# A change to a kernel

A Trainium2 kernel in raw Bass. Each change is traced through the code before it is run; then its result is given, and at the end why.

## The inputs

From the reference program:

~~~python
kernel_name = 'mk_gps_d2_gnn_r8_f8d8bc'
~~~

The reference program's inputs, by name, type and shape:

~~~text
x: float32 [6250, 256]
src: int32 [100000]
dst: int32 [100000]
edge_type_4: int32 [100000]
edge_type_8: int32 [100000]
L0_gnn_weights: float32 [4, 4, 256, 256]
L0_gnn_roots: float32 [4, 256, 256]
L0_gnn_biases: float32 [4, 256]
L0_gnn_ln_gamma: float32 [4, 256]
L0_gnn_ln_beta: float32 [4, 256]
L0_mix_Wqkv: float32 [768, 256]
L0_mix_ln1_g: float32 [256]
L0_mix_ln1_b: float32 [256]
L0_mix_W1: float32 [256, 256]
L0_mix_b1: float32 [256]
L0_mix_W2: float32 [256, 256]
L0_mix_b2: float32 [256]
L0_mix_ln2_g: float32 [256]
L0_mix_ln2_b: float32 [256]
L0_ffn_attention_mask: float32 [8, 1, 1, 512]
L0_ffn_wr: float32 [256, 1]
L0_ffn_br: float32 [1]
L0_ffn_w1: float32 [256, 1024]
L0_ffn_b1: float32 [1024]
L0_ffn_w2: float32 [1024, 256]
L0_ffn_b2: float32 [256]
L1_gnn_weight: float32 [8, 256, 256]
L1_gnn_gamma: float32 [256]
L1_gnn_beta: float32 [256]
L1_mix_wq: float32 [256, 256]
L1_mix_wk: float32 [256, 256]
L1_mix_wv: float32 [256, 256]
L1_mix_wo: float32 [256, 256]
L1_mix_bo: float32 [256]
L1_mix_ln_k_g: float32 [64]
L1_mix_ln_k_b: float32 [64]
L1_mix_ln_v_g: float32 [64]
L1_mix_ln_v_b: float32 [64]
L1_ffn_Wr: float32 [256, 8]
L1_ffn_br: float32 [8]
L1_ffn_W1: float32 [8, 256, 512]
L1_ffn_b1: float32 [8, 512]
L1_ffn_W2: float32 [8, 512, 256]
L1_ffn_b2: float32 [8, 256]
L1_ffn_gamma: float32 [256]
L1_ffn_beta: float32 [256]
~~~

## The kernel

This version passes the check below. Parts that the changes do not touch are left out, as marked.

~~~python
from contextlib import ExitStack
import concourse.bass as bass
from concourse import mybir
ALU = mybir.AluOpType
ACT = mybir.ActivationFunctionType
AX = mybir.AxisListType
F32 = mybir.dt.float32
BF16 = mybir.dt.bfloat16
I32 = mybir.dt.int32
ds = bass.ds
P = 128
N = 6250
D = 256
KH = D // P
E = 100000
NT = -(-N // P)
GT = 7
NG = NT // GT
NP = NT * P
LAST = N - (NT - 1) * P
GR = GT * P
CH = ((0, 4), (4, 3))
DEPTH, REL0, REL1 = 4, 4, 8
EPS = 1e-5
SLOTS = 17
# ... lines 26 to 30 left out
SB = -(-STEPS // P)
# ... lines 32 to 38 left out
    def __init__(self):
        self.used = [0] * 8
# ... lines 41 to 48 left out
        def turn(j, g):
            b, first, step = turns[j]
            return b, g * step + first
# ... lines 52 to 54 left out
def group(resident, g):
    return resident[:, ds(g * (GT * D), GT * D)].rearrange("p (k c) -> p k c", c=D)
# ... lines 57 to 65 left out
    return eng.snap(reg, min_val=0, max_val=NT - 1)
def gate(eng, c):
    eng.sem_inc(c.gates[str(eng.engine)], 1)
def transposed(pe, c, src, turn, j0, g, ready=None):
    for h in range(KH):
        for n, (k0, m) in enumerate(CH):
            b, t = turn(j0 + 2 * h + n, g)
            pe.wait_ge(c.bank_free[b], t)
            gate(pe, c)
            for k in range(k0, k0 + m):
                last = c.nc.tensor.transpose(c.bank[b][:, (k - k0) * P:(k - k0 + 1) * P], src(k, h), c.ident[:])
            last.then_inc(c.bank_full[b], 1)
def evacuate_transposed(act, c, dst, turn, j0, g, done):
    for h in range(KH):
        for n, (k0, m) in enumerate(CH):
            b, t = turn(j0 + 2 * h + n, g)
            act.wait_ge(c.bank_full[b], t)
            c.nc.scalar.copy(dst[:, h, k0 * P:(k0 + m) * P], c.bank[b][:, 0:m * P]).then_inc(c.bank_free[b], 1)
    act.wait_ge(c.bank_free[b], t + 1)
    act.sem_inc(done, 1)
def stats(dve, c, src, g, s_bn, s_mv):
    for k in range(GT):
        c.nc.vector.bn_stats(c.bn[:, k, :], src(k)).then_inc(s_bn, 1)
    dve.wait_ge(s_bn, (g + 1) * GT)
    gate(dve, c)
    for k in range(GT):
        c.nc.vector.bn_aggr(c.mv[:, k, :], c.bn[:, k, :]).then_inc(s_mv, 1)
def rstd(pool, c, g, s_mv, s_rs, s_tmp):
    pool.wait_ge(s_mv, (g + 1) * GT)
    c.nc.gpsimd.tensor_tensor(c.ve[:], c.mv[:, :, 1], c.eps7[:], ALU.add).then_inc(s_tmp, 1)
    pool.wait_ge(s_tmp, g + 1)
    c.nc.gpsimd.tensor_tensor(c.rs[:], c.ve[:], c.pow7[:], ALU.pow).then_inc(s_rs, 1)
# ... lines 98 to 101 left out
    first = i * ROOT_STEPS
# ... lines 103 to 123 left out
def normalise(dve, c, dst, src, g, s_rs, done):
    dve.wait_ge(s_rs, g + 1)
    gate(dve, c)
    for k in range(GT):
        ins = c.nc.vector.tensor_scalar(dst(k), src(k), c.mv[:, k, 0:1], c.rs[:, k:k + 1], ALU.subtract, ALU.mult)
        ins.then_inc(done, 1)
# ... lines 130 to 132 left out
    at = [0]
    def cut(*shape):
        n = 1
        for s in shape:
            n *= s
        view = resident[:, at[0]:at[0] + n]
        at[0] += n
        assert at[0] <= size
        names = "abcd"[:len(shape)]
        if len(shape) == 1:
            return view
        return view.rearrange(f"p ({' '.join(names)}) -> p {' '.join(names)}", **dict(zip(names, shape)))
    return cut
class Phase:
    def __init__(self, nc, name):
        self.nc, self.name, self.held, self.stack = nc, name, [], ExitStack()
    def sem(self, name):
        self.held.append(self.nc.alloc_semaphore(f"{self.name}_{name}"))
        return self.held[-1]
    def sems(self, names):
        return [self.sem(n) for n in names.split()]
    def sb(self, name, shape, dtype=F32):
        return self.stack.enter_context(self.nc.sbuf_tensor(f"{self.name}_{name}", shape, dtype))
# ... lines 156 to 161 left out
def edges_and_tables(nc, c, a, msg, hot, w, vecs, away, own_room):
# ... lines 163 to 165 left out
    stored = lambda m, g: (g * per[ways[m]] + ways[:m].count(ways[m])) * 16
# ... lines 167 to 170 left out
    with Phase(nc, "edges") as ph:
        sb, sem = ph.sb, ph.sem
        xt = hot[:, 0:KH * GR].rearrange("p (h r) -> p h r", h=KH)
# ... lines 174 to 182 left out
        mv, less_mean, ve, rs, shift, less_one = cut_msg(NT, 2), cut_msg(NT), cut_msg(NT), cut_msg(NT), cut_msg(NT), cut_msg(GT)
# ... lines 184 to 186 left out
        rows = cut_free(SB * 4 * P).bitcast(I32).rearrange("p (b n) -> p b n", b=SB)
        late = cutter(c.res[:, SB * 4 * P:])
        pairs, pairs2 = (c.res[:, SB * 4 * P + n * NT * NT:SB * 4 * P + (n + 1) * NT * NT].rearrange("p (t u) -> p t u", u=NT)
                         for n in range(2))
# ... lines 191 to 209 left out
        s_in, s_rec, s_recd, s_gat, s_tl, s_tr = (sem(n) for n in (
            "edges_in", "records_made", "records_stored", "records_gathered", "step_tiles_stored", "tile_row_loaded"))
# ... lines 212 to 216 left out
        (s_bn, s_mv, s_one, s_pow, s_nrm, s_cols, s_xt, s_prod, s_out, s_root, s_rooted, s_bias, s_w, s_vec) = ph.sems(
            "partial variance minus_one rstd_steps normal columns_turned columns_out products evicted root_products roots_out biased "
            "weights_in vectors_in")
        s_kept = [sem(f"first_rows_kept{g}") for g in range(NG)]
        s_norm_kept, s_cols_kept = sem("normal_kept"), [sem(f"columns_kept{n}") for n in range(2)]
        s_store = [sem(f"tables_stored{o}") for o in range(6)]
        rows_of = lambda d, g: d[g * GR:(g + 1) * GR, :].rearrange("(t p) d -> p t d", p=P)
        state = lambda t: c.xn[:, t * D:(t + 1) * D]
        with nc.Block() as block:
# ... lines 226 to 493 left out
            def _(pe):
                mm = nc.tensor.matmul
                def turn_chunk(n, g):
# ... lines 497 to 501 left out
                    for h in range(KH):
                        for k in range(k0, k0 + m):
                            at = (g * GT + k) * D + h * P
                            ins = nc.tensor.transpose(c.bank[h][:, (k - k0) * P:(k - k0 + 1) * P], c.xn[:, at:at + P], c.ident[:])
                        ins.then_inc(s_cols, 1)
                def multiply(n, g):
                    k0, m = CH[n]
# ... lines 509 to 549 left out
class EdgeSum:
    def __init__(self, nc, c):
        self.nc, self.c = nc, c
        self.landed = [c.sem(f"message{s}_landed") for s in range(SLOTS)]
        self.hot_ready, self.away_ready, self.act_hot_ready, self.summed, self.added = (
            c.sem(n) for n in ("hot_made", "distances_made", "scalar_hot_made", "steps_summed", "steps_added"))
        self.tiles = None
    def use(self, msg, hot, away, rows, weighted):
        self.msg, self.hot, self.away, self.rows, self.weighted = msg, hot, away, rows, weighted
    def sums(self, n, s):
        return self.c.bank[4 + (n * SLOTS + s) % SUM_SLOTS][:, 0:D]
    def gpsimd(self, pool, n, table):
        for s in range(SLOTS):
            if n:
                pool.wait_ge(self.summed, (n - 1) * SLOTS + s + 1)
            at = n % NT * SLOTS + s
# ... lines 566 to 568 left out
    def one_hot(self, n, s):
        at, c = n % NT * SLOTS + s, self.c
        to, local, weight = self.hot[:, s, :], c.local[:, at:at + 1], c.weight[:, at:at + 1]
# ... lines 572 to 576 left out
    def scalar_hots(self, act, n, h):
# ... lines 578 to 582 left out
        for k, s in enumerate(slots):
            at = n % NT * SLOTS + s
# ... lines 585 to 587 left out
        for k, s in enumerate(slots):
            at, odd = n % NT * SLOTS + s, n % NT * (SLOTS // 2) + s // 2
            if self.weighted:
                bias, scale = c.weight[:, at:at + 1], c.less[:, odd:odd + 1]
            else:
                bias, scale = c.ones[:, 0:1], -1.0
# ... lines 594 to 599 left out
    def vector(self, dve, n, after, last=False):
        tiles = self.tiles
        for s in range(SLOTS):
# ... lines 603 to 605 left out
            at = self.c.agg[:, ds(tiles[s] * D, D)]
# ... lines 607 to 634 left out
class Post:
    def __init__(self, nc, c, ph, cut, scratch, vecs, w):
        self.nc, self.c, self.vecs, self.w = nc, c, vecs, w
        self.u, self.ex, self.xs, self.xt, self.outs = cut(D), cut(D), scratch(D), scratch(KH, P), scratch(2, 2 * D)
        self.bn, self.mv, self.half, self.rs, self.tmp = cut(6), cut(2, 2), cut(2), cut(2), cut(2)
        (self.s_bn, self.s_mv, self.s_root, self.s_u1, self.s_u2, self.s_neg, self.s_exp, self.s_elu, self.s_new, self.s_kept,
         self.s_turned, self.s_xt, self.s_prod, self.s_out, self.s_base) = (ph.sem(f"post_{n}") for n in (
            "partial", "variance", "root_steps", "scaled", "normal", "negative_part", "exp", "elu", "state_made", "state_kept",
            "turned", "xt", "products", "evicted", "base_made"))
        self.s_store = [ph.sem(f"post_stored{j}") for j in range(2)]
# ... lines 645 to 728 left out
class Keys0:
    cols = 1
    def __init__(self, nc, c, ph, w, ex, post):
        self.nc, self.c = nc, c
        cut, cut_ex = cutter(w), cutter(ex)
        self.wt, self.xt, self.er, self.rr, self.v1 = cut(KH, 2 * D), cut(KH, P), cut(D), cut(D), cut(KH, P + 4)
        self.zero, self.kv = cut_ex(KH * (P + 1)), cut_ex(KH, P + 4)
        (self.s_in, self.s_set, self.s_xt, self.s_mm, self.s_act, self.s_k, self.s_real, self.s_sum,
         self.s_bd, self.s_dma) = (ph.sem(f"keys_{n}") for n in (
            "weights_in", "set", "xt_loaded", "products", "results", "made", "real_made", "summed", "diagonal", "dma"))
# ... lines 739 to 793 left out
    def scalar(self, act, i, first, second):
        c, sc = self.c, self.nc.scalar
        if first:
            act.wait_ge(self.s_mm, i + 2)
            act.wait_ge(self.s_sum, i + 1)
            sc.activation(self.er, c.bank[0][:, 0:D], ACT.Exp).then_inc(self.s_act, 1)
            sc.activation(self.rr, c.bank[0][:, 0:D], ACT.Relu).then_inc(self.s_act, 1)
            sc.copy(self.v1[:, :, 0:P], c.bank[0][:, D:2 * D].rearrange("p (a m) -> p a m", a=KH)).then_inc(self.s_act, 1)
# ... lines 802 to 811 left out
class RowsBehind:
    cols = 2
    def __init__(self, nc, c, ph, name, ex, post):
        self.nc, self.c = nc, c
        cut = self.cut_ex = cutter(ex)
        self.u = cut(D)
        self.bn, self.shift = cut(6), cut(1)
        self.mv, self.rs = post.mv[:, 1, :], post.rs[:, 1:2]
        (self.s_in, self.s_turned, self.s_xt, self.s_mm, self.s_act, self.s_mm2, self.s_t, self.s_u, self.s_bn, self.s_mv,
         self.s_rs, self.s_hat, self.s_gam, self.s_bet, self.s_done, self.s_dma) = (
            ph.sem(f"{name}_{n}") for n in (
                "weights_in", "turned", "xt", "first_products", "first_results", "second_products", "rows_begun", "rows_made",
 "partial", "variance", "rstd", "normal", "gamma", "beta", "done", "dma"))
# ... lines 825 to 843 left out
        self.nc.scalar.activation(self.u, self.u, ACT.Identity, bias=self.shift[:, 0:1], scale=self.rs[:, 0:1])\
            .then_inc(self.s_hat, 1)
    def turn(self, pe, x, xt_bank):
        for h in range(KH):
            ins = self.nc.tensor.transpose(xt_bank[:, h * P:(h + 1) * P], x[:, h * P:(h + 1) * P], self.c.ident[:])
        ins.then_inc(self.s_turned, 1)
# ... lines 850 to 855 left out
class Attend(RowsBehind):
    def __init__(self, nc, c, ph, w, ex, post):
        super().__init__(nc, c, ph, "attend", ex, post)
        cut = cutter(w)
        self.wq, self.kv, self.vec = cut(KH, D), cut(KH, P + 4), cut(2, D)
        self.x, self.xt, self.et, self.rt, self.z = cut(D), cut(KH, P), cut(KH, P), cut(KH, P), cut(KH, 4)
        self.done = self.cut_ex(D)
        self.s_x, self.s_q, self.s_den, self.s_rec = (ph.sem(f"attend_{n}") for n in ("loaded", "queries", "denominators", "reciprocals"))
# ... lines 864 to 908 left out
    def scalar(self, act, i, first, second):
        c, sc = self.c, self.nc.scalar
        flat = lambda x: x.rearrange("p h r -> p (h r)")
        if second:
            self.norm(act, i)
        if first:
            act.wait_ge(self.s_mm, i + 2)
            act.wait_ge(self.s_mm2, i + 1)
            sc.activation(flat(self.et), c.bank[0][:, 0:D], ACT.Exp).then_inc(self.s_act, 1)
            sc.activation(flat(self.rt), c.bank[0][:, 0:D], ACT.Relu).then_inc(self.s_act, 1)
# ... lines 919 to 952 left out
class Feed(RowsBehind):
    def __init__(self, nc, c, ph, w, ex, post):
        super().__init__(nc, c, ph, "feed", ex, post)
        cut = cutter(w)
        self.w1, self.w2, self.vec = cut(KH, D), cut(KH, D), cut(3, D)
        self.x, self.xt, self.ht = cut(D), cut(KH, P), cut(KH, P)
        self.b1, self.first_x, self.done = self.cut_ex(KH), self.cut_ex(D), self.cut_ex(D)
        self.s_first, self.s_put = (ph.sem(f"feed_{n}") for n in ("first_rows_loaded", "rows_put"))
# ... lines 961 to 1050 left out
class Ffn0:
    def __init__(self, nc, c, ph, room, post, n0):
        self.nc, self.c, self.post, self.n0 = nc, c, post, n0
        cut = cutter(room)
        self.w1, self.w2, self.vec = cut(KH, 4 * D), cut(8, D), cut(2, D)
        self.b1, self.br, self.sc, self.bn, self.shift = cut(8), cut(1), cut(3), cut(6), cut(1)
        self.x, self.u, self.hat = cut(D), cut(D), cut(D)
        self.ht = post.outs.rearrange("p o n -> p (o n)").rearrange("p (m r) -> p m r", m=8)
        self.xt, self.junk = post.xt, cut(D)
        self.mv, self.rs = post.mv[:, 1, :], post.rs[:, 1:2]
# ... lines 1061 to 1064 left out
    def begin_sync(self, sp, a):
# ... lines 1066 to 1069 left out
        sp.dma_start(self.vec[:, 0, :], a["L0_ffn_wr"].rearrange("d o -> o d").to_broadcast([P, D]),
                     allow_slow_non_contiguous=True).then_inc(self.s_in, 16)
# ... lines 1072 to 1160 left out
        self.nc.scalar.activation(self.hat, self.u, ACT.Identity, bias=self.shift[:, 0:1], scale=self.rs[:, 0:1])\
# ... lines 1162 to 1168 left out
    def hidden(self, act, j, b):
# ... lines 1170 to 1173 left out
        for m in range(4 * b, 4 * b + 4):
            self.nc.scalar.activation(self.ht[:, m, :], self.c.bank[b][:, (m - 4 * b) * P:(m - 4 * b + 1) * P], ACT.Gelu_apprx_tanh,
                                      bias=self.b1[:, m:m + 1]).then_inc(self.s_act, 1)
# ... lines 1177 to 1182 left out
def gnn0(nc, c, a):
    W, roots = a["L0_gnn_weights"], a["L0_gnn_roots"]
    with Phase(nc, "gnn0") as ph:
        sb = ph.sb
# ... lines 1187 to 1199 left out
        s_w, s_tabs, s_vec = ph.sems("weights_in layer_tables vectors_in")
# ... lines 1201 to 1205 left out
        with nc.Block() as block:
# ... lines 1207 to 1311 left out
            def _(pool):
                for l in range(DEPTH):
                    if l:
                        for j in range(2):
                            pool.wait_ge(post.s_store[j], l * NT * 16 + 16)
# ... lines 1317 to 1320 left out
            def _(dve):
                dve.sem_inc(post.s_base, 1)
                edges.begin_vector(dve, 0)
                for l, work in enumerate(behind):
# ... lines 1325 to 1328 left out
                    dve.wait_ge(s_vec, l * 48 + 48)
# ... lines 1330 to 1338 left out
                dve.wait_ge(s_vec, LASTL * 48 + 48)
# ... lines 1340 to 1351 left out
                for s in (1, 2, 3):
                    root_steps(dve, c, post.rs, post.half, post.tmp, post.mv[:, :, 1], post.s_root, DEPTH * NT, 4 * (s - 1), 4 * s)
                drain(ffn.vector(dve, NT - 1, last))
def spread(dram_vec, n=D):
    return dram_vec.rearrange("(a n) -> a n", a=1).to_broadcast([P, n])
def weights0(nc, c, a, wt):
    nat = c.agg[:, 0:10 * D].rearrange("p (b i) -> p b i", i=D)
    with Phase(nc, "weights0") as ph:
        s_in, s_made, s_out = ph.sems("natural_in weights_turned weights_parked")
        turn = c.ledger.plan([0, 1, 2, 3, 4], 1)
        with nc.Block() as block:
            @block.sync
            def _(sp):
# ... lines 1365 to 1367 left out
                sp.dma_start(c.wt_d, wt).then_inc(s_out, 16)
                sp.wait_ge(s_out, 16)
            @block.tensor
            def _(pe):
                pe.wait_ge(s_in, 48)
                for j in range(5):
                    b, t = turn(j, 0)
                    pe.wait_ge(c.bank_free[b], t)
                    for h in range(KH):
                        for n in range(2):
                            ins = nc.tensor.transpose(c.bank[b][:, (2 * h + n) * P:(2 * h + n + 1) * P],
                                                      nat[:, 2 * j + n, h * P:(h + 1) * P], c.ident[:])
                    ins.then_inc(c.bank_full[b], 1)
            @block.scalar
            def _(act):
                for j in range(5):
                    b, t = turn(j, 0)
                    act.wait_ge(c.bank_full[b], t)
                    nc.scalar.copy(wt[:, :, j * D:(j + 1) * D],
# ... lines 1387 to 1438 stand in the diff
        cnt, top, width = (ph.sb(n, [P, 1]) for n in ("cnt", "top", "width"))
        mark, up, dn, counts = (ph.sb(n, [P, WAYS + 1]) for n in ("mark", "up", "dn", "counts"))
        lo, hi = mark[:, 0:1], mark[:, WAYS:WAYS + 1]
        over = ph.sb("over", [P, WAYS + 1, NT])
        junk, above, equal, off, off2, lim = (ph.sb(n, [P, NT]) for n in ("junk", "above", "equal", "off", "off2", "lim"))
        before = ph.sb("before", [P, P])
        s_v, s_max, s_cnt, s_tot = ph.sems("vector_steps maximum counted totalled")
        s_ends, s_width, s_mark, s_over, s_ud, s_far = ph.sems("ends_made width_made marks_made compared up_down far_ends_moved")
        s_rank, = ph.sems("ranked")
        turn = c.ledger.plan([0, 1], 1)
        with nc.Block() as block:
            @block.gpsimd
            def _(pool):
                pool.wait_ge(s_v, 2)
                nc.gpsimd.partition_all_reduce(width[:], top[:], P, bass.bass_isa.ReduceOp.max).then_inc(s_max, 1)
            @block.tensor
            def _(pe):
                with pe.Fori(0, ROUNDS) as i:
                    pe.wait_ge(s_cnt, i + 1)
                    nc.tensor.matmul(c.bank[2][:, 0:WAYS + 1], c.ones[:], counts[:], start=True, stop=True).then_inc(s_tot, 1)
                pe.wait_ge(s_rank, 1)
                nc.tensor.matmul(c.bank[0][:, 0:NT], before[:], equal[:], start=True, stop=True)
                nc.tensor.matmul(c.bank[0][:, 64:64 + NT], c.ones[:], equal[:], start=True, stop=True)
                nc.tensor.matmul(c.bank[0][:, 128:129], c.ones[:], cnt[:], start=True, stop=True).then_inc(c.bank_full[0], 1)
            @block.vector
            def _(dve):
                v = nc.vector
                done = [0]
                def then(ins):
                    done[0] += 1
                    ins.then_inc(s_v, 1)
                    dve.wait_ge(s_v, done[0])
# ... lines 1471 to 1478 left out
                marks = mark[:].unsqueeze(2).to_broadcast([P, WAYS + 1, NT])
                scores = score[:].unsqueeze(1).to_broadcast([P, WAYS + 1, NT])
                total = c.bank[2][:, 0:WAYS + 1]
                with dve.Fori(0, ROUNDS) as i:
                    dve.wait_ge(s_ends, i * 2 + 2)
                    v.tensor_scalar(width[:], hi, lo, 1.0 / WAYS, ALU.subtract, ALU.mult).then_inc(s_width, 1)
# ... lines 1485 to 1503 left out
                v.tensor_tensor(equal[:], equal[:], above[:], ALU.subtract).then_inc(s_rank, 1)
                dve.wait_ge(c.bank_full[0], turn(0, 0)[1])
# ... lines 1506 to 1516 left out
                dve.sem_inc(c.bank_free[0], 1)
                dve.sem_inc(c.bank_free[1], 1)
                dve.sem_inc(c.bank_full[1], 1)
def weights1(nc, c, a, names, nat, wt):
    J = len(names)
    with Phase(nc, "weights1" + names[0]) as ph:
        s_in, = ph.sems("natural_in")
        turn = c.ledger.plan(list(range(J)), 1)
        with nc.Block() as block:
# ... lines 1526 to 1530 left out
            def _(pe):
                pe.wait_ge(s_in, 16 * J)
                for j in range(J):
                    b, t = turn(j, 0)
                    pe.wait_ge(c.bank_free[b], t)
# ... lines 1536 to 1547 left out
def tables1(nc, c, a, take):
    W = a["L1_gnn_weight"]
    with Phase(nc, "tables1") as ph:
        cut = carver(c.agg)
        stage, xt, outs = cut(GT, D), cut(KH, GR), cut(4, 4 * D)
        w = ph.sb("w", [P, KH, REL1 * D])
        s_in, s_xt, s_half, s_half2, s_xtu, s_copy, s_x2, s_bn, s_mv, s_rs, s_tmp, s_nrm, s_msk = ph.sems(
            "weights_in xt halves_made other_halves_made xt_used copied x_made partial variance rstd sum normal masked")
        s_store = [ph.sem(f"stored{o}") for o in range(4)]
        turn = c.ledger.plan([j % 8 for j in range(4 + 4 * GT)], NG)
        per = [4, 4, 3, 3]
        with nc.Block() as block:
            @block.sync
            def _(sp):
# ... lines 1562 to 1567 left out
                with sp.Fori(0, NG) as g:
                    for k in range(GT):
                        at = ds(g * GR + k * P, P)
# ... lines 1571 to 1651 left out
class Keys1:
    HD, NH = 64, 8
    def __init__(self, nc, c, ph, wt):
        self.nc, self.c, self.wt = nc, c, wt
        NH = self.NH
        self.x, self.xt = ph.sb("x", [P, D]), ph.sb("xt", [P, KH, P])
        self.hat = ph.sb("hat", [P, NH, self.HD])
        self.bn, self.mv = ph.sb("kv_bn", [P, NH, 6]), ph.sb("kv_mv", [P, NH, 2])
        self.ve, self.rs, self.tmp, self.shift = (ph.sb(n, [P, NH]) for n in ("kv_ve", "kv_rs", "kv_tmp", "kv_shift"))
# ... lines 1661 to 1664 left out
    def scalar(self, act, i, first, second):
        if first:
            self.stage(act, i)
        if second:
            act.wait_ge(self.s_sum, i)
            act.wait_ge(self.s_rs, i)
            for n in range(self.NH):
                self.nc.scalar.activation(self.hat[:, n, :], self.c.bank[1][:, n * self.HD:(n + 1) * self.HD], ACT.Identity,
                                          bias=self.shift[:, n:n + 1], scale=self.rs[:, n:n + 1]).then_inc(self.s_hat, 1)
    def stage(self, act, i):
# ... lines 1675 to 1693 left out
    def turn(self, pe, i):
        pe.wait_ge(self.s_x, i + 1)
        gate(pe, self.c)
        for h in range(KH):
            ins = self.nc.tensor.transpose(self.c.bank[0][:, h * P:(h + 1) * P], self.x[:, h * P:(h + 1) * P], self.c.ident[:])
        ins.then_inc(self.s_turned, 1)
# ... lines 1700 to 1714 left out
    def tensor(self, pe, i, first, second):
        def after(s):
            if s == 1 and first:
                self.turn(pe, i)
            if s == 8 and second:
                self.sums(pe, i - 1)
            if s == 10 and first:
                self.keys(pe, i)
        return after
# ... lines 1724 to 1748 left out
class Moments1:
    WITHIN = 64
    def __init__(self, nc, c, ph, pick, work, less):
        self.nc, self.c, self.pick, self.cen, self.sq, self.less = nc, c, pick, work[:, 0, :], work[:, 1, :], less
        self.column, self.totals = c.bank[0][:, D:2 * D], c.bank[3][:, D:2 * D]
        self.s_set, self.s_col, self.s_cen, self.s_sq, self.s_spread = ph.sems(
            "moments_set columns_summed centred squared spread_summed")
# ... lines 1756 to 1765 left out
    def columns(self, pe, r, n, t):
        c, mm = self.c, self.nc.tensor.matmul
# ... lines 1768 to 1773 left out
        mm(self.totals, self.into_row(r), tile, start=False, stop=False)
    def spread(self, pe, r):
        pe.wait_ge(self.s_sq, r + 1)
        self.nc.tensor.matmul(self.totals, self.into_row(self.WITHIN), self.sq, start=False, stop=False)            .then_inc(self.s_spread, 1)
    def tensor(self, pe, r, n, t):
        def after(s):
            if s == 0 and r:
                pe.wait_ge(self.s_cen, r)
            if s == 10:
                self.columns(pe, r, n, t)
            if s == 13 and r:
                self.spread(pe, r - 1)
        return after
# ... lines 1787 to 1796 left out
    def scalar(self, act, r):
        act.wait_ge(self.s_cen, r + 1)
        if r:
            act.wait_ge(self.s_spread, r)
        self.nc.scalar.activation(self.sq, self.cen, ACT.Square).then_inc(self.s_sq, 1)
# ... lines 1802 to 1808 left out
        s_in, s_agg, s_acc = ph.sems("rows_in sums_cleared sums_read")
# ... lines 1810 to 1861 left out
def mix1_matrix(nc, c, a, acc, wo, mx):
    HD = Keys1.HD
    with Phase(nc, "matrix1") as ph:
# ... lines 1865 to 1867 left out
        s_in, s_v, s_m = ph.sems("weights_in vector_steps factors_made")
        tail = c.ledger.plan([0, 1], 1)
        with nc.Block() as block:
# ... lines 1871 to 1880 left out
            def _(dve):
                v = nc.vector
                done = [0]
# ... lines 1884 to 1924 left out
def batch_norm(nc, c, a, scale):
    row = Moments1.WITHIN
    with Phase(nc, "batch") as ph:
        sums, own, gam, eps, power, mean = (ph.sb(n, [P, D]) for n in ("sums", "own", "gam", "eps", "power", "mean"))
        rank_rows, rows, part = ph.sb("rank_rows", [1, NT]), ph.sb("rows", [P, 1]), ph.sb("part", [P, 1])
        s_in, s_v, s_p, s_sums, s_rows, s_own, s_mean, s_turned, s_apart, s_cen = ph.sems(
            "gamma_in vector_steps pool_steps sums_read rows_counted apart_made means_spread rows_turned apart_spread centred")
        with nc.Block() as block:
# ... lines 1933 to 1944 left out
            def _(dve):
                v = nc.vector
                done = [0]
# ... lines 1948 to 1984 left out
def mix1_main(nc, c, a, scale, mx, total):
    with Phase(nc, "mix1") as ph:
        stage, nrm = ph.sb("stage", [P, GT, D]), ph.sb("norm", [P, GT, D])
        xt = ph.sb("xt", [P, KH, GR])
        bias, bo = ph.sb("bias", [P, 1, D]), ph.sb("bo", [P, 1, D])
# ... lines 1990 to 1992 left out
        turn = c.ledger.plan([j % 8 for j in range(4 + 4)] + [0], NG)
        with nc.Block() as block:
# ... lines 1995 to 2050 left out
            def _(dve):
                v = nc.vector
                v.memset(total[:], 0.0).then_inc(s_acc, 1)
                with dve.Fori(0, NG) as g:
                    dve.wait_ge(s_bb, g + 1)
                    v.tensor_tensor(group(c.res, g), group(c.res, g), group(c.agg, g), ALU.add).then_inc(s_r, 1)
                    dve.wait_ge(s_r, g + 1)
                    for n in range(4):
                        b, t = turn(4 + n, g)
                        w = min(2, GT - 2 * n)
                        dve.wait_ge(c.bank_full[b], t)
                        x = tile_of(c.res, g, 2 * n, 0, w * D)
                        v.tensor_tensor(x, x, c.bank[b][:, 0:w * D], ALU.add).then_inc(s_y, 1)
                        dve.wait_ge(s_y, g * 4 + (n + 1))
                        dve.sem_inc(c.bank_free[b], 1)
# ... lines 2066 to 2068 left out
                    dve.wait_ge(s_nrm, (g + 1) * GT)
# ... lines 2070 to 2072 left out
                    dve.wait_ge(c.bank_full[b], t)
# ... lines 2074 to 2076 left out
                    dve.sem_inc(c.bank_free[b], 1)
                    dve.wait_ge(s_copy, g + 1)
def router(nc, c, a, total, chosen, share):
    NE = 8
    CAP = float(-(-N * 5 // (4 * NE)))
    with Phase(nc, "router") as ph:
# ... lines 2083 to 2088 left out
        s_in, s_v, s_e, s_w, s_bc = ph.sems("weights_in vector_steps differences_made shares_made exponentials")
        turn = c.ledger.plan([0, 1], 1)
        with nc.Block() as block:
            @block.sync
            def _(sp):
                sp.dma_start(wr[:],
                             a["L1_ffn_Wr"].rearrange("(a d) e -> a e d", a=1), allow_slow_non_contiguous=True).then_inc(s_in, 16)
                sp.dma_start(br[:], a["L1_ffn_br"].rearrange("(a e) -> a e", a=1)).then_inc(s_in, 16)
            @block.tensor
            def _(pe):
                pe.wait_ge(s_w, 1)
                nc.tensor.matmul(c.bank[0][:, 0:2], c.ones[0:1, :], val[:], start=True, stop=True).then_inc(c.bank_full[0], 1)
                pe.sem_inc(c.bank_full[1], 1)
# ... lines 2102 to 2110 left out
            def _(dve):
                v = nc.vector
                done = [0]
                def then(ins):
                    done[0] += 1
                    ins.then_inc(s_v, 1)
                    dve.wait_ge(s_v, done[0])
                dve.wait_ge(s_in, 32)
                then(v.tensor_scalar(em[:], total[0:1, :], 1.0 / N, None, ALU.mult))
# ... lines 2120 to 2122 left out
                def softmax(n, x, y):
                    then(v.tensor_reduce(m1[:], x[:], AX.X, ALU.max))
                    then(v.tensor_scalar(x[:], x[:], m1[:, 0:1], None, ALU.subtract))
# ... lines 2126 to 2131 left out
                then(v.tensor_scalar(lg[:], lg[:], CAP / N, None, ALU.min))
                softmax(2, lg, ex)
                me = lg[:].unsqueeze(2).to_broadcast([1, NE, NE])
                other = lg[:].unsqueeze(1).to_broadcast([1, NE, NE])
                no = c.iota[0:1, 0:NE]
                then(v.tensor_tensor(gt[:], other, me, ALU.is_equal))
                then(v.tensor_tensor(tri[:], no.unsqueeze(1).to_broadcast([1, NE, NE]), no.unsqueeze(2).to_broadcast([1, NE, NE]),
                                     ALU.is_lt))
                then(v.tensor_tensor(tri[:], tri[:], gt[:], ALU.mult))
                then(v.tensor_tensor(gt[:], other, me, ALU.is_gt))
                then(v.tensor_tensor(gt[:], gt[:], tri[:], ALU.add))
                then(v.tensor_reduce(rank[:], gt[:], AX.X, ALU.add))
                then(v.tensor_tensor(two[:], rank[:].unsqueeze(1).to_broadcast([1, 2, NE]),
                                     c.iota[0:1, 0:2].unsqueeze(2).to_broadcast([1, 2, NE]), ALU.is_equal))
                then(v.tensor_tensor(gt[:, 0:2, :], two[:], no.unsqueeze(1).to_broadcast([1, 2, NE]), ALU.mult))
                then(v.tensor_reduce(pick[:], gt[:, 0:2, :], AX.X, ALU.add))
                then(v.tensor_copy(chosen[:], pick[:]))
                then(v.tensor_tensor(gt[:, 0:2, :], two[:], lg[:].unsqueeze(1).to_broadcast([1, 2, NE]), ALU.mult))
                then(v.tensor_reduce(val[:], gt[:, 0:2, :], AX.X, ALU.add))
                softmax(3, val, val)
                dve.sem_inc(s_w, 1)
                dve.wait_ge(c.bank_full[0], turn(0, 0)[1])
                then(v.tensor_copy(share[:], c.bank[0][:, 0:2]))
# ... lines 2155 to 2258 stand in the diff
    ctx = ExitStack()
    with ctx:
        sb = lambda n, s, d: ctx.enter_context(nc.sbuf_tensor(n, s, d))
        c.sem = lambda n: ctx.enter_context(nc.semaphore(n))
        c.ledger = Ledger()
        c.bank = [ctx.enter_context(nc.psum_tensor(f"bank{b}", [P, 512], F32)) for b in range(8)]
        c.bank_full = [c.sem(f"bank_full{b}") for b in range(8)]
        c.bank_free = [c.sem(f"bank_free{b}") for b in range(8)]
        c.gates = {str(e.engine): c.sem(f"waits_passed_{n}") for n, e in
                   (("pe", nc.tensor), ("act", nc.scalar), ("dve", nc.vector), ("pool", nc.gpsimd), ("sp", nc.sync))}
        c.regs = [[nc.vector.alloc_register(f"tile{n}_{u}") for u in range(SLOTS + 1)] for n in range(2)]
        c.rank_reg = {str(e.engine): e.alloc_register("ranked") for e in (nc.vector, nc.scalar, nc.sync, nc.tensor)}
        c.res = sb("residual", [P, NT * D], F32)
        c.xn = sb("state", [P, NT * D], F32)
        c.agg = sb("sums", [P, NT * D], F32)
        c.s_x = c.sem("x_in")
        c.ident = sb("ident", [P, P], F32)
        c.ones = sb("ones", [P, P], F32)
        c.iota = sb("iota", [P, P], F32)
        c.eps7 = sb("eps7", [P, GT], F32)
        c.pow7 = sb("pow7", [P, GT], F32)
        c.bn = sb("bn", [P, GT, 6], F32)
        c.mv = sb("mv", [P, GT, 2], F32)
        c.ve = sb("ve", [P, GT], F32)
        c.rs = sb("rs", [P, GT], F32)
# ... lines 2284 to 2303 left out
        with nc.sbuf_tensor("less", [P, NT * (SLOTS // 2)], F32) as less:
            c.less = less
            c.xn, c.res = c.res, c.xn
            gnn0(nc, c, a)
        with ExitStack() as l1:
            small = lambda n, s, d=F32: l1.enter_context(nc.sbuf_tensor(n, s, d))
# ... lines 2310 to 2312 left out
            chosen, share = small("chosen", [1, 2], I32), small("share", [P, 2])
            select(nc, c, score, take)
            with nc.sbuf_tensor("acc1", [P, 4 * P + KH], F32) as acc:
                with nc.sbuf_tensor("wt1", [P, KH, 2 * D], F32) as wt:
# ... lines 2317 to 2326 left out
def constants(nc, c, x):
    s_x, s_pad, s_c, s_v, s_free = c.s_x, *(c.sem(n) for n in ( "pad_cleared", "constants_made", "ident_cleared", "real_step"))
    with nc.Block() as block:
        @block.sync
        def _(sp):
# ... lines 2332 to 2334 left out
            sp.dma_start(c.res[0:LAST, (NT - 1) * D:NT * D], x[(NT - 1) * P:N, :]).then_inc(s_x, 16)
        @block.gpsimd
        def _(pool):
            g = nc.gpsimd
            g.memset(c.res[:, (NT - 1) * D:NT * D], 0.0).then_inc(s_pad, 1)
            g.memset(c.ident[:], 0.0).then_inc(s_v, 1)
            g.memset(c.ones[:], 1.0).then_inc(s_c, 1)
# ... lines 2342 to 2351 left out
        def _(dve):
            v = nc.vector
            v.memset(c.eps7[:], EPS).then_inc(s_c, 1)
            v.memset(c.pow7[:], -0.5).then_inc(s_c, 1)
# ... lines 2356 to 2374 left out
~~~

## The check

Each version is built for the chip and then run in the instruction-level simulator with its race detector on. The run must end, and the outputs must be finite and agree with the reference within bounds. A version can fail by a data race, a semaphore race, a deadlock, NaN or inf, wrong values, a read of memory that it has not written, or a refusal by the build. The simulator fills memory that was never written with NaN and refuses most reads of bytes that still belong to an earlier tile.

## Change 1, to the kernel above

~~~diff
--- before.py
+++ after.py
@@ -1387,52 +1387,6 @@
                                    c.bank[b][:].rearrange("p (h o) -> p h o", h=KH)).then_inc(s_made, 1)
                     act.wait_ge(s_made, j + 1)
                     act.sem_inc(c.bank_free[b], 1)
-class Mlp:
-    NU = 4 + 16 + 4
-    BANKS = [j % 8 for j in range(NU)]
-    def __init__(self, nc, c, ph, turn, stage, cut, w1, w2, b1, act_fn):
-        self.nc, self.c, self.turn, self.stage, self.w1, self.w2, self.b1, self.fn = nc, c, turn, stage, w1, w2, b1, act_fn
-        self.xt = cut(KH, GR)
-        self.ht = [cut(8, w * P) for _, w in CH]
-        self.s_xt, self.s_hid, self.s_used = ph.sems("mlp_xt mlp_hidden mlp_hidden_used")
-    def tensor(self, pe, g):
-        nc, c, turn = self.nc, self.c, self.turn
-        transposed(pe, c, lambda k, h: self.stage[:, k, h * P:(h + 1) * P], turn, 0, g)
-        pe.wait_ge(self.s_xt, g + 1)
-        for n, (k0, w) in enumerate(CH):
-            for m in range(8):
-                b, t = turn(4 + 8 * n + m, g)
-                pe.wait_ge(c.bank_free[b], t)
-                for h in range(KH):
-                    ins = nc.tensor.matmul(c.bank[b][:, 0:w * P], self.w1[:, h, m * P:(m + 1) * P],
-                                           self.xt[:, h, k0 * P:(k0 + w) * P], start=(h == 0), stop=(h == KH - 1))
-                ins.then_inc(c.bank_full[b], 1)
-        for n, (k0, w) in enumerate(CH):
-            pe.wait_ge(self.s_hid, g * 16 + (8 * n + 8))
-            for r in range(2):
-                b, t = turn(20 + 2 * n + r, g)
-                pe.wait_ge(c.bank_free[b], t)
-                for k in range(2 * r, min(2 * r + 2, w)):
-                    for m in range(8):
-                        ins = nc.tensor.matmul(c.bank[b][:, (k % 2) * D:(k % 2 + 1) * D], self.ht[n][:, m, k * P:(k + 1) * P],
-                                               self.w2[:, m, :], start=(m == 0), stop=(m == 7))
-                ins.then_inc(c.bank_full[b], 1)
-        pe.wait_ge(c.bank_full[b], t)
-        pe.sem_inc(self.s_used, 1)
-    def scalar(self, act, g):
-        nc, c, turn = self.nc, self.c, self.turn
-        act.wait_ge(self.s_used, g + 1)
-        evacuate_transposed(act, c, self.xt, turn, 0, g, self.s_xt)
-        for n, (k0, w) in enumerate(CH):
-            for m in range(8):
-                b, t = turn(4 + 8 * n + m, g)
-                act.wait_ge(c.bank_full[b], t)
-                nc.scalar.activation(self.ht[n][:, m, :], c.bank[b][:, 0:w * P], self.fn, bias=self.b1[:, m:m + 1])\
-                    .then_inc(self.s_hid, 1)
-                act.wait_ge(self.s_hid, g * 16 + (8 * n + m + 1))
-                act.sem_inc(c.bank_free[b], 1)
-    def pairs(self):
-        return [(20 + 2 * n + r, k0 + 2 * r, min(2, w - 2 * r)) for n, (k0, w) in enumerate(CH) for r in range(2)]
 def select(nc, c, score, take):
     ROUNDS, WAYS = 16, 16
     with Phase(nc, "select") as ph:
@@ -2155,104 +2109,177 @@
                 dve.sem_inc(c.bank_free[0], 1)
                 dve.sem_inc(c.bank_free[1], 1)
 def experts(nc, c, a, chosen, share, out):
+    H_BANKS, Y_BANKS = (2, 3, 4, 5), (6, 7)
+    LASTG = NG - 1
     with Phase(nc, "experts") as ph:
         cut = carver(c.agg)
-        stage = cut(GT, D)
+        xts = [cut(KH, GR) for _ in range(2)]
+        ht = [cut(8, w * P) for _, w in CH]
         w1, w2, b1 = ph.sb("w1", [P, KH, 4 * D]), ph.sb("w2", [P, 8, D]), ph.sb("b1", [P, 8])
-        u = ph.sb("rows", [P, GT, D])
-        done_rows = ph.sb("done", [P, GT, D])
+        rows = [ph.sb(f"rows{n}", [P, GT, D]) for n in range(2)]
         vec, b2 = ph.sb("vec", [P, 2, D]), ph.sb("b2", [P, 2, D])
-        turn = c.ledger.plan(Mlp.BANKS, NG)
-        mlp = Mlp(nc, c, ph, turn, stage, cut, w1, w2, b1, ACT.Gelu)
-        (s_in, s_w, s_stage, s_u, s_y, s_bn, s_mv, s_rs, s_tmp, s_nrm, s_gam, s_bet, s_out, s_store) = ph.sems(
-            "weights_in weighted staged rows_biased rows_summed partial variance rstd sum normal gamma beta rows_done stored")
+        mv, rs, ve = ph.sb("means", [P, GT, 2]), ph.sb("rstd", [P, GT]), ph.sb("spread", [P, GT])
+        (s_w1, s_w2, s_b1, s_vec, s_scaled, s_cols, s_xt, s_prod, s_hid, s_y, s_u, s_added, s_bn, s_mv, s_tmp, s_rs, s_nrm, s_gam,
+         s_bet, s_out) = ph.sems(
+            "first_weights_in second_weights_in first_bias_in vectors_in weighted columns_turned columns_out hidden_products activated "
+            "products rows_biased products_added partial variance sum rstd normal gamma beta rows_done")
+        s_store = [ph.sem(f"stored{n}") for n in range(2)]
+        chunks = [(g, n) + CH[n] for g in range(NG) for n in range(2)]
         with nc.Block() as block:
             @block.sync
             def _(sp):
-                for i in range(2):
-                    e = sp.value_load(chosen[0:1, i:i + 1], min_val=0, max_val=7)
-                    one = ds(e, 1)
+                ones = [ds(sp.value_load(chosen[0:1, i:i + 1], min_val=0, max_val=7), 1) for i in range(2)]
+                for i, one in enumerate(ones):
                     for h in range(KH):
                         sp.dma_start(w1[:, h, i * 2 * D:(i + 1) * 2 * D],
-                                     a["L1_ffn_W1"][one, h * P:(h + 1) * P, :].rearrange("e p f -> p (e f)")).then_inc(s_in, 16)
+                                     a["L1_ffn_W1"][one, h * P:(h + 1) * P, :].rearrange("e p f -> p (e f)")).then_inc(s_w1, 16)
+                for i, one in enumerate(ones):
+                    for m in range(4):
+                        sp.dma_start(b1[:, 4 * i + m:4 * i + m + 1],
+                                     a["L1_ffn_b1"][one, m * P:(m + 1) * P].rearrange("e p -> p e"),
+                                     allow_slow_non_contiguous=True).then_inc(s_b1, 16)
+                for i, one in enumerate(ones):
                     for m in range(4):
                         sp.dma_start(w2[:, 4 * i + m, :],
-                                     a["L1_ffn_W2"][one, m * P:(m + 1) * P, :].rearrange("e p o -> p (e o)")).then_inc(s_in, 16)
-                        sp.dma_start(b1[:, 4 * i + m:4 * i + m + 1],
-                                     a["L1_ffn_b1"][one, m * P:(m + 1) * P].rearrange("e p -> p e"),
-                                     allow_slow_non_contiguous=True).then_inc(s_in, 16)
-                    sp.dma_start(b2[:, i, :], a["L1_ffn_b2"][one, :].to_broadcast([P, D])).then_inc(s_in, 16)
+                                     a["L1_ffn_W2"][one, m * P:(m + 1) * P, :].rearrange("e p o -> p (e o)")).then_inc(s_w2, 16)
+                    sp.dma_start(b2[:, i, :], a["L1_ffn_b2"][one, :].to_broadcast([P, D])).then_inc(s_w2, 16)
                 for j, n in enumerate(("gamma", "beta")):
-                    sp.dma_start(vec[:, j, :], spread(a["L1_ffn_" + n])).then_inc(s_in, 16)
-                sp.sem_inc(s_store, 16)
-                with sp.Fori(0, NG - 1) as g:
-                    sp.wait_ge(s_out, g + 1)
-                    sp.dma_start(out[ds(g * GR, GR), :].rearrange("(k p) d -> p k d", p=P), done_rows[:]).then_inc(s_store, 16)
-                sp.wait_ge(s_out, NG)
-                at = (NG - 1) * GR
-                sp.dma_start(out[at:at + (GT - 1) * P, :].rearrange("(k p) d -> p k d", p=P), done_rows[:, 0:GT - 1, :])\
-                    .then_inc(s_store, 16)
-                sp.dma_start(out[N - LAST:N, :], done_rows[0:LAST, GT - 1, :]).then_inc(s_store, 16)
-                sp.wait_ge(s_store, 16 * (NG + 2))
+                    sp.dma_start(vec[:, j, :], spread(a["L1_ffn_" + n])).then_inc(s_vec, 16)
+                for i, (g, n, k0, w) in enumerate(chunks):
+                    sp.wait_ge(s_out, i + 1)
+                    u, at = rows[g % 2], (g * GT + k0) * P
+                    if i < len(chunks) - 1:
+                        sp.dma_start(out[at:at + w * P, :].rearrange("(k p) d -> p k d", p=P), u[:, k0:k0 + w, :]).then_inc(s_store[n], 16)
+                    else:
+                        sp.dma_start(out[at:at + (w - 1) * P, :].rearrange("(k p) d -> p k d", p=P), u[:, k0:GT - 1, :])\
+                            .then_inc(s_store[n], 16)
+                        sp.dma_start(out[N - LAST:N, :], u[0:LAST, GT - 1, :]).then_inc(s_store[n], 16)
+                sp.wait_ge(s_vec, 32)
+                sp.wait_ge(s_store[0], 16 * NG)
+                sp.wait_ge(s_store[1], 16 * NG + 16)
             @block.tensor
             def _(pe):
-                pe.sem_inc(mlp.s_used, 1)
-                pe.wait_ge(s_w, 4)
-                with pe.Fori(0, NG) as g:
-                    pe.wait_ge(s_stage, g + 1)
-                    mlp.tensor(pe, g)
+                mm = nc.tensor.matmul
+                def turn(g):
+                    for n, (k0, w) in enumerate(CH):
+                        if 2 * g + n:
+                            pe.wait_ge(s_xt, 4 * g + 2 * n)
+                        for h in range(KH):
+                            for k in range(k0, k0 + w):
+                                at = (g * GT + k) * D + h * P
+                                ins = nc.tensor.transpose(c.bank[h][:, (k - k0) * P:(k - k0 + 1) * P], c.xn[:, at:at + P], c.ident[:])
+                            ins.then_inc(s_cols, 1)
+                def first(g):
+                    for n, (k0, w) in enumerate(CH):
+                        pe.wait_ge(s_xt, 4 * g + 2 * n + 2)
+                        for m in range(8):
+                            done = 16 * g + 8 * n + m
+                            if done >= len(H_BANKS):
+                                pe.wait_ge(s_hid, done - len(H_BANKS) + 1)
+                            for h in range(KH):
+                                ins = mm(c.bank[H_BANKS[m % 4]][:, 0:w * P], w1[:, h, m * P:(m + 1) * P],
+                                         xts[g % 2][:, h, k0 * P:(k0 + w) * P], start=(h == 0), stop=(h == KH - 1))
+                            ins.then_inc(s_prod, 1)
+                def second(g):
+                    for n, (k0, w) in enumerate(CH):
+                        pe.wait_ge(s_hid, 16 * g + 8 * n + 8)
+                        for r in range(2):
+                            if 4 * g + 2 * n + r >= 2:
+                                pe.wait_ge(s_added, 4 * g + 2 * n + r - 1)
+                            for k in range(2 * r, min(2 * r + 2, w)):
+                                for m in range(8):
+                                    ins = mm(c.bank[Y_BANKS[r]][:, (k % 2) * D:(k % 2 + 1) * D], ht[n][:, m, k * P:(k + 1) * P],
+                                             w2[:, m, :], start=(m == 0), stop=(m == 7))
+                            ins.then_inc(s_y, 1)
+                turn(0)
+                pe.wait_ge(s_w1, 64)
+                for g in range(NG):
+                    first(g)
+                    if g < LASTG:
+                        turn(g + 1)
+                    if g == 0:
+                        pe.wait_ge(s_scaled, 4)
+                    second(g)
             @block.scalar
             def _(act):
-                act.wait_ge(s_in, 24 * 16)
-                with act.Fori(0, NG) as g:
-                    act.wait_ge(mlp.s_used, g + 1)
-                    act.wait_ge(s_u, g + 1)
-                    gate(act, c)
-                    nc.scalar.copy(stage, group(c.xn, g)).then_inc(s_stage, 1)
-                    mlp.scalar(act, g)
+                act.wait_ge(s_b1, 8 * 16)
+                for g in range(NG):
+                    for n, (k0, w) in enumerate(CH):
+                        if g:
+                            act.wait_ge(s_y, 4 * (g - 1) + 2 * n + 2)
+                        for m in range(8):
+                            act.wait_ge(s_prod, 16 * g + 8 * n + m + 1)
+                            nc.scalar.activation(ht[n][:, m, :], c.bank[H_BANKS[m % 4]][:, 0:w * P], ACT.Gelu, bias=b1[:, m:m + 1])\
+                                .then_inc(s_hid, 1)
             @block.gpsimd
             def _(pool):
                 p = nc.gpsimd
-                pool.wait_ge(s_w, 4)
-                pool.sem_inc(s_u, 1)
-                with pool.Fori(0, NG) as g:
-                    pool.wait_ge(s_stage, g + 1)
-                    pool.wait_ge(s_y, g * 5 + 1)
-                    p.tensor_tensor(u[:], stage, b2[:, 0:1, :].to_broadcast([P, GT, D]), ALU.add).then_inc(s_u, 1)
-                    rstd(pool, c, g, s_mv, s_rs, s_tmp)
-                    pool.wait_ge(s_nrm, (g + 1) * GT)
-                    p.tensor_tensor(u[:], u[:], vec[:, 0:1, :].to_broadcast([P, GT, D]), ALU.mult).then_inc(s_gam, 1)
+                for i, (g, n, k0, w) in enumerate(chunks):
+                    r = slice(k0, k0 + w)
+                    if n == 0:
+                        if g == 0:
+                            pool.wait_ge(s_scaled, 4)
+                        if g > 1:
+                            for m in range(2):
+                                pool.wait_ge(s_store[m], 16 * (g - 1))
+                        gate(pool, c)
+                        p.tensor_tensor(rows[g % 2][:], group(c.xn, g), b2[:, 0:1, :].to_broadcast([P, GT, D]), ALU.add).then_inc(s_u, 1)
+                    pool.wait_ge(s_mv, g * GT + k0 + w)
+                    gate(pool, c)
+                    p.tensor_tensor(ve[:, r], mv[:, r, 1], c.eps7[:, r], ALU.add).then_inc(s_tmp, 1)
+                    pool.wait_ge(s_tmp, i + 1)
+                    p.tensor_tensor(rs[:, r], ve[:, r], c.pow7[:, r], ALU.pow).then_inc(s_rs, 1)
             @block.vector
             def _(dve):
                 v = nc.vector
-                dve.wait_ge(s_in, 24 * 16)
+                def columns_out(g):
+                    if g > 1:
+                        dve.wait_ge(s_prod, 16 * (g - 1))
+                    for n, (k0, w) in enumerate(CH):
+                        for h in range(KH):
+                            dve.wait_ge(s_cols, 4 * g + 2 * n + h + 1)
+                            v.tensor_copy(xts[g % 2][:, h, k0 * P:(k0 + w) * P], c.bank[h][:, 0:w * P]).then_inc(s_xt, 1)
+                columns_out(0)
+                dve.wait_ge(s_w2, 10 * 16)
                 for i in range(2):
                     x = w2[:, 4 * i:4 * i + 4, :]
-                    v.tensor_scalar(x, x, share[:, i:i + 1], None, ALU.mult).then_inc(s_w, 1)
-                v.tensor_scalar(b2[:, 0, :], b2[:, 0, :], share[:, 0:1], None, ALU.mult).then_inc(s_w, 1)
-                dve.wait_ge(s_w, 3)
-                v.scalar_tensor_tensor(b2[:, 0, :], b2[:, 1, :], share[:, 1:2], b2[:, 0, :], ALU.mult, ALU.add).then_inc(s_w, 1)
-                dve.sem_inc(s_y, 1)
-                tile = lambda k: u[:, k, :]
-                with dve.Fori(0, NG) as g:
-                    dve.wait_ge(s_u, g + 2)
-                    for n, (j, k, w) in enumerate(mlp.pairs()):
-                        b, t = turn(j, g)
-                        dve.wait_ge(c.bank_full[b], t)
-                        x = u[:, k:k + w, :].rearrange("p k d -> p (k d)")
-                        v.tensor_tensor(x, x, c.bank[b][:, 0:w * D], ALU.add).then_inc(s_y, 1)
-                        dve.wait_ge(s_y, g * 5 + (n + 2))
-                        dve.sem_inc(c.bank_free[b], 1)
-                    stats(dve, c, tile, g, s_bn, s_mv)
-                    normalise(dve, c, tile, tile, g, s_rs, s_nrm)
-                    dve.wait_ge(s_gam, g + 1)
-                    v.tensor_tensor(u[:], u[:], vec[:, 1:2, :].to_broadcast([P, GT, D]), ALU.add).then_inc(s_bet, 1)
-                    dve.wait_ge(s_bet, g + 1)
-                    dve.wait_ge(s_store, (g + 1) * 16)
+                    v.tensor_scalar(x, x, share[:, i:i + 1], None, ALU.mult).then_inc(s_scaled, 1)
+                v.tensor_scalar(b2[:, 0, :], b2[:, 0, :], share[:, 0:1], None, ALU.mult).then_inc(s_scaled, 1)
+                dve.wait_ge(s_scaled, 3)
+                v.scalar_tensor_tensor(b2[:, 0, :], b2[:, 1, :], share[:, 1:2], b2[:, 0, :], ALU.mult, ALU.add).then_inc(s_scaled, 1)
+                dve.wait_ge(s_vec, 32)
+                for i, (g, n, k0, w) in enumerate(chunks):
+                    if n == 0 and g < LASTG:
+                        columns_out(g + 1)
+                    if n == 0:
+                        dve.wait_ge(s_u, g + 1)
+                    u = rows[g % 2]
+                    x = u[:, k0:k0 + w, :]
+                    for r in range(2):
+                        m = min(2, w - 2 * r)
+                        z = u[:, k0 + 2 * r:k0 + 2 * r + m, :].rearrange("p k d -> p (k d)")
+                        dve.wait_ge(s_y, 4 * g + 2 * n + r + 1)
+                        gate(dve, c)
+                        v.tensor_tensor(z, z, c.bank[Y_BANKS[r]][:, 0:m * D], ALU.add).then_inc(s_added, 1)
+                    dve.wait_ge(s_added, 4 * g + 2 * n + 2)
+                    if i:
+                        dve.wait_ge(s_mv, g * GT + k0)
+                    for k in range(k0, k0 + w):
+                        v.bn_stats(c.bn[:, k, :], u[:, k, :]).then_inc(s_bn, 1)
+                    dve.wait_ge(s_bn, g * GT + k0 + w)
                     gate(dve, c)
-                    v.tensor_tensor(done_rows[:], u[:], group(c.res, g), ALU.add).then_inc(s_out, 1)
-                    dve.wait_ge(s_out, g + 1)
-                    dve.sem_inc(s_y, 1)
+                    for k in range(k0, k0 + w):
+                        v.bn_aggr(mv[:, k, :], c.bn[:, k, :]).then_inc(s_mv, 1)
+                    dve.wait_ge(s_rs, i + 1)
+                    gate(dve, c)
+                    for k in range(k0, k0 + w):
+                        v.tensor_scalar(u[:, k, :], u[:, k, :], mv[:, k, 0:1], rs[:, k:k + 1], ALU.subtract, ALU.mult).then_inc(s_nrm, 1)
+                    dve.wait_ge(s_nrm, g * GT + k0 + w)
+                    v.tensor_tensor(x, x, vec[:, 0:1, :].to_broadcast([P, w, D]), ALU.mult).then_inc(s_gam, 1)
+                    dve.wait_ge(s_gam, i + 1)
+                    v.tensor_tensor(x, x, vec[:, 1:2, :].to_broadcast([P, w, D]), ALU.add).then_inc(s_bet, 1)
+                    dve.wait_ge(s_bet, i + 1)
+                    v.tensor_tensor(x, x, group(c.res, g)[:, k0:k0 + w, :], ALU.add).then_inc(s_out, 1)
 def program(nc, a, out):
     c = Core()
     c.nc = nc
~~~

### Trace

1. The diff, hunk by hunk.
   - `Mlp` is removed: its ledger turns, `bank_full`/`bank_free` use and `mlp_*` semaphores.
   - `experts` setup: `xts` (two) and `ht` (two) are cut from `c.agg`; `rows0`/`rows1` replace `rows` and `done`; there are new `mv`, `rs`, `ve`; 20 semaphores plus `s_store[0..1]`; `chunks` has 14 entries.
   - sync: weight loads are split over `s_w1`, `s_b1`, `s_w2`, `s_vec`; one store goes out per chunk, two for the last, on `s_store[n]`.
   - tensor: `turn` (banks 0, 1), `first` (banks 2 to 5), `second` (banks 6, 7).
   - scalar: Gelu from banks 2 to 5 into `ht`.
   - gpsimd: bias rows and rstd.
   - vector: `columns_out`, weight scaling, sums, norm, residual.

2. Space. `c.agg` holds 49*256 = 12544 floats per partition. The cuts are 2*1792 + 8*512 + 8*384 = 10752, which fits. The two `rows` tiles replace `rows` and `done` at equal size, and the small tiles add 112 bytes.

3. Loads. `s_w1` gets 4 DMAs and is waited at 64; `s_b1` gets 8, waited at 128; `s_w2` gets 8 + 2, waited at 160; `s_vec` gets 2, waited at 32. Each wait is for the whole total, so no partial count can satisfy it. PE reads `w2` only after `s_scaled` 4, and the Pool reads `b2` after the same value.

4. Banks 0 and 1. Does PE overwrite columns still being copied? `turn(g)` waits `s_xt` at `4 * g + 2 * n`. For g=0, n=1 that is 2, so both copies of chunk 0 are done. For g=6, n=1 it is 26, all copies before that chunk. DVE waits `s_cols` at `4 * g + 2 * n + h + 1`, the exact transpose. PE completes in program order by the Trainium skill's TensorE page, so the increment on the last transpose covers the others.

5. `xts`. `columns_out(2)` rewrites slot 0 after `s_prod` 16, which is all of `first(0)`. `columns_out(6)` waits 80, all of `first(0..4)`, and slot 0 was last read by `first(4)`. The reader waits `s_xt` at `4 * g + 2 * n + 2`. These agree.

6. Banks 2 to 5. Product `done` waits `s_hid` at done-3. For done=4 that is 1, the activation of product 0 in the same bank; for done=111 it is 108, after product 107. ACT waits `s_prod` for its own product. `ht[n]` is rewritten after `s_y` at `4 * (g - 1) + 2 * n + 2`: for g=1, n=0 that is 2, both outputs of `second(0)` chunk 0. Closed.

7. Banks 6 and 7. Use number q = 4g+2n+r waits `s_added` at q-1, so use q-2 of that bank has been read. For q=2 it is 1; for q=27 it is 26. The column halves are opened one after the other, each group finishing before the next `start`. With w=3, r=1 only k=2 is written, and DVE reads `0:m * D` with m=1.

8. Is there a cycle? In `turn(g+1)` the second chunk waits for DVE to reach `columns_out(g + 1)`, which follows DVE's chunk (g-1, 1). That needs `second(g-1)`, already issued by PE, and Pool rstd, which needs only DVE statistics. For g=0 DVE needs the weight loads alone. `columns_out(g+1)` needs `s_prod` 16g, also issued earlier. No cycle appears.

9. Statistics. `c.bn` is rewritten after `s_mv` at `g * GT + k0`. `mv` and `rs` of a chunk are reused only after DVE passed `s_nrm` for it a group earlier. `pool.wait_ge(s_tmp, i + 1)` orders the sum before the power. Gamma, beta and residual are each separated by a wait, and `s_out` becomes i+1 on the last write. The Pool touches only SBUF operands.

10. Reuse of `rows`. Group g and group g-2 share a tile. The Pool writes `rows[g % 2][:]` after `for m in range(2): pool.wait_ge(s_store[m], 16 * (g - 1))`. For g=2 this asks 16 of each semaphore, meant to be the stores of group 0. Which stores can increment `s_store[0]` by then? Sync runs `sp.wait_ge(s_out, i + 1)` and then the store with `.then_inc(s_store[n], 16)`. It never waits for `s_store` until the end.

11. Hand run at g=2. Before its i=4 trip the Pool has passed `s_mv` 14 for chunk (1, 1). DVE reaches those statistics only after issuing the residual add of (1, 0), which makes `s_out` 3. Sync may therefore issue the (1, 0) store on `s_store[0]` while the Pool stands at `s_store[0] >= 16`. The (0, 0) store may still be in flight on the same semaphore. The same holds for (1, 1), whose `s_rs` was already produced, against (0, 1) on `s_store[1]`.

12. Does the shared sync queue order them? The Trainium skill's DMA page says no: completion is not FIFO per issuing engine, and two DMAs in flight on one semaphore can fill each other's count, so each in-flight slot needs its own. Here the semaphores are indexed by chunk `n`, whereas the slots are indexed by `g % 2`. A count of 16 can come from either store or a mixture.

13. Does another line close it? Up to the Pool's wait at g=2, `s_out`, `s_mv` and `s_u` say that compute is done, nothing about a store landing. For g=6 the wait is 80, and the stores of groups 4 and 5 may again overlap. The pattern recurs for g=2 to 6. If it passes early, the Pool write also overlaps bytes that the old store reads, a data race as consequence.

14. Final waits: `s_store[0]` 112 for 7 stores and `s_store[1]` 128 for 8 are full totals. The last store covers rows 5888 to 6143 and then 6144 to 6249, which is correct.

15. Weighing: banks, columns, hidden tiles and values come out consistent. The one open place is `pool.wait_ge(s_store[m], 16 * (g - 1))`, first met at g=2, where stores of two groups can meet one wait. The semaphore fault comes before the data overlap it permits, so a semaphore race is the forecast. A pass stays possible if the detector orders one queue's completions.

Verdict before the run: it fails with a semaphore race (chance of passing: 22 in 100).

### Result

The version failed with a semaphore race.

~~~text
SemaphoreRace: Pool (I-128150) waits for semaphore $168 experts_stored0 >= 16, which can be met by SP (I-126958) (incremented it to 16) and also by SP (I-126962) (incremented it to 32): on hardware the wait may pass after either.
~~~

## Trying a fix

Step 11 found it: Pool's `experts_stored0 >= 16` at g=2 is met by SP's store of chunk (0, 0), counting to 16, or of (1, 0), counting to 32. Each of the four slots, by `g % 2` and `n`, needs its own semaphore; the final totals follow.

~~~diff
--- before.py
+++ after.py
@@ -2124,5 +2124,5 @@
             "first_weights_in second_weights_in first_bias_in vectors_in weighted columns_turned columns_out hidden_products activated "
             "products rows_biased products_added partial variance sum rstd normal gamma beta rows_done")
-        s_store = [ph.sem(f"stored{n}") for n in range(2)]
+        s_store = [ph.sem(f"stored{n}") for n in range(4)]
         chunks = [(g, n) + CH[n] for g in range(NG) for n in range(2)]
         with nc.Block() as block:
@@ -2149,13 +2149,14 @@
                     sp.wait_ge(s_out, i + 1)
                     u, at = rows[g % 2], (g * GT + k0) * P
+                    stored = s_store[g % 2 * 2 + n]
                     if i < len(chunks) - 1:
-                        sp.dma_start(out[at:at + w * P, :].rearrange("(k p) d -> p k d", p=P), u[:, k0:k0 + w, :]).then_inc(s_store[n], 16)
+                        sp.dma_start(out[at:at + w * P, :].rearrange("(k p) d -> p k d", p=P), u[:, k0:k0 + w, :]).then_inc(stored, 16)
                     else:
                         sp.dma_start(out[at:at + (w - 1) * P, :].rearrange("(k p) d -> p k d", p=P), u[:, k0:GT - 1, :])\
-                            .then_inc(s_store[n], 16)
-                        sp.dma_start(out[N - LAST:N, :], u[0:LAST, GT - 1, :]).then_inc(s_store[n], 16)
+                            .then_inc(stored, 16)
+                        sp.dma_start(out[N - LAST:N, :], u[0:LAST, GT - 1, :]).then_inc(stored, 16)
                 sp.wait_ge(s_vec, 32)
-                sp.wait_ge(s_store[0], 16 * NG)
-                sp.wait_ge(s_store[1], 16 * NG + 16)
+                for stored, count in zip(s_store, (4, 5, 3, 3)):
+                    sp.wait_ge(stored, 16 * count)
             @block.tensor
             def _(pe):
@@ -2222,5 +2223,5 @@
                         if g > 1:
                             for m in range(2):
-                                pool.wait_ge(s_store[m], 16 * (g - 1))
+                                pool.wait_ge(s_store[g % 2 * 2 + m], 16 * (g // 2))
                         gate(pool, c)
                         p.tensor_tensor(rows[g % 2][:], group(c.xn, g), b2[:, 0:1, :].to_broadcast([P, GT, D]), ALU.add).then_inc(s_u, 1)
~~~

Each Pool wait now counts only stores of its own slot: 16 at g=2 and g=3, 48 at g=6. The slot's next store follows that wait through `s_u`, the vector chain and `s_out`, so it cannot fill the count early. Final totals 64, 80, 48 and 48 cover all 15 stores. Two more semaphores are needed, a small risk; the larger one is a fault that this message hid. A pass is likely. Chance of passing: 84 in 100.

The patched version passed the check.

The pass confirms that one semaphore for each of the four slots removes the semaphore race and that no second fault stops the check; the patched version was not run on a chip. The patch cures the fault and adds no wait to the loop: both `rows` tiles stay and stores of two groups may still overlap. The price is two more semaphores. The try says that each of the four slots needs its own semaphore, which is stricter than the rule: the Pool waits for both stores of a group before it reuses the tile, so one semaphore for each `g % 2`, waited for at `32 * (g // 2)`, would also keep every store that the wait does not count behind it (not run). The index, the Pool's counts and the final totals were run only together.

## Why change 1 failed

An increment that a wait did not count is safe when it is ordered after that wait, or after the increments that the wait counted; here it is ordered after neither. The Trainium skill's DMA page supplies the second half: completion is not FIFO per issuing engine.

On a chip the Pool could overwrite `rows[0]` while the old store reads it, so harm is possible (not run).

Formerly `dve.wait_ge(s_store, (g + 1) * 16)` before writing `done_rows` kept one group's stores in flight.

The trace in hindsight. The forecast was right. Steps 10 to 12 decided it, and they hold. Step 8 says too much with "needs only DVE statistics": in the Pool's program order the rstd also comes after the group's `s_store` waits from g=2 on, which need stores of earlier groups only, so there is still no cycle. The result settles the doubt in step 15 about whether the detector orders one queue's completions: it does not here. That doubt was a guess; no step that decided rested on left-out lines.

To carry over. When a change lets DMAs of two buffer slots be in flight at once, check for each wait that guards reuse of a slot that every increment it does not count is ordered after the wait or after the increments it counts. A semaphore for each slot is one way to get this.
